# Layer-1 attention pipeline: its last six steps are re-scheduled on the scalar, tensor and vector engines with a shorter lag

A Trainium2 kernel in raw Bass, reviewed for correctness before it was run.

## The reference

~~~python
import numpy as np
import jax
import jax.numpy as jnp
def _softmax(x, axis=-1):
    return jax.nn.softmax(x, axis=axis)
def _gelu(x):
    return jax.nn.gelu(x, approximate=True)
def _silu(x):
    return jax.nn.silu(x)
def _sigmoid(x):
    return jax.nn.sigmoid(x)
def _layernorm(x, axis=-1, eps=1e-05):
    m = jnp.mean(x, axis=axis, keepdims=True)
    v = jnp.var(x, axis=axis, keepdims=True)
    return (x - m) / jnp.sqrt(v + eps)
def _scatter_add(tgt, idx, src, axis=0):
    return tgt.at[idx].add(src)
def _segment_sum(src, seg, n):
    return jax.ops.segment_sum(src, seg, n)
kernel_name = 'mk_gnn_resnorm_d2_gnn_r8_4a3870'
def setup_inputs(seed: int=0):
    np.random.seed(seed)
    _w = jnp.asarray
    def _rec_inputs():
        import jax
        import jax.numpy as jnp
        _gk = jax.random.key(seed)
        x = -0.000202 + 1 * jax.random.normal(jax.random.fold_in(_gk, 1), (12500, 64), jnp.float32)
        src = jax.random.randint(jax.random.fold_in(_gk, 2), (200000,), 0, 12500, jnp.int32)
        dst = jnp.minimum((12500 * jax.random.uniform(jax.random.fold_in(_gk, 3), (200000,)) ** 2.0).astype(jnp.int32), 99999)
        _o = jnp.argsort(dst, stable=True)
        src = src[_o]
        dst = dst[_o]
        edge_attr_32 = 0.000102155 + 1.00015 * jax.random.normal(jax.random.fold_in(_gk, 13), (200000, 32), jnp.float32)
        edge_type_8 = jax.random.randint(jax.random.fold_in(_gk, 15), (200000,), 0, 8, jnp.int32)
        return (x, src, dst, edge_attr_32, edge_type_8)
    x, src, dst, edge_attr_32, edge_type_8 = _rec_inputs()
    def _L0_gnn_setup():
        import jax, jax.numpy as jnp
        import numpy as np
        N_NODES = 12500
        N_EDGES = 125000
        N_GRAPHS = 16
        D_NODE = 64
        D_EDGE = 32
        D_GLOB = 32
        OUT_DIM = 64
        IN1 = 2 * D_NODE + D_EDGE + D_GLOB
        IN2 = D_NODE + OUT_DIM + D_GLOB
        key = jax.random.key(seed)
        ks = jax.random.split(key, 9)
        x = jax.random.normal(ks[0], (N_NODES, D_NODE), dtype=jnp.float32)
        edge_index = jax.random.randint(ks[1], (2, N_EDGES), 0, N_NODES, dtype=jnp.int64 if jax.config.jax_enable_x64 else jnp.int32)
        edge_attr = jax.random.normal(ks[2], (N_EDGES, D_EDGE), dtype=jnp.float32)
        u = jax.random.normal(ks[3], (N_GRAPHS, D_GLOB), dtype=jnp.float32)
        batch = jnp.sort(jax.random.randint(ks[4], (N_NODES,), 0, N_GRAPHS))
        W1 = jax.random.normal(ks[5], (IN1, OUT_DIM), dtype=jnp.float32) / np.sqrt(IN1)
        b1 = jnp.zeros((OUT_DIM,), dtype=jnp.float32)
        W2 = jax.random.normal(ks[6], (IN2, OUT_DIM), dtype=jnp.float32) / np.sqrt(IN2)
        b2 = jnp.zeros((OUT_DIM,), dtype=jnp.float32)
        return {'x': x, 'edge_index': edge_index, 'edge_attr': edge_attr, 'u': u, 'batch': batch, 'W1': W1, 'b1': b1, 'W2': W2, 'b2': b2}
    _L0_gnn_all = _L0_gnn_setup()
    _L0_gnn_in = {k: v for k, v in _L0_gnn_all.items() if k in ('u', 'W1', 'b1', 'W2', 'b2')}
    del _L0_gnn_all
    def _L1_gnn_setup():
        import jax, jax.numpy as jnp
        import numpy as np
        N_NODES = 6250
        N_EDGES = 100000
        IN_DIM = 64
        OUT_DIM = 64
        NUM_RELS = 8
        key = jax.random.key(seed)
        k1, k2, k3, k4, k5, k6 = jax.random.split(key, 6)
        h = jax.random.normal(k1, (N_NODES, IN_DIM), dtype=jnp.float32)
        fc_weight = jax.random.normal(k2, (NUM_RELS, IN_DIM, OUT_DIM), dtype=jnp.float32) * 0.1
        attn_weight = jax.random.normal(k3, (NUM_RELS, 2 * OUT_DIM, 1), dtype=jnp.float32) * 0.1
        src = jax.random.randint(k4, (N_EDGES,), 0, N_NODES, dtype=jnp.int32)
        dst = jax.random.randint(k5, (N_EDGES,), 0, N_NODES, dtype=jnp.int32)
        etype = jax.random.randint(k6, (N_EDGES,), 0, NUM_RELS, dtype=jnp.int32)
        return {'h': h, 'fc_weight': fc_weight, 'attn_weight': attn_weight, 'src': src, 'dst': dst, 'etype': etype}
    _L1_gnn_all = _L1_gnn_setup()
    _L1_gnn_in = {k: v for k, v in _L1_gnn_all.items() if k in ('fc_weight', 'attn_weight')}
    del _L1_gnn_all
    return {'x': x, 'src': src, 'dst': dst, 'edge_attr_32': edge_attr_32, 'edge_type_8': edge_type_8, 'L0_gnn_u': _L0_gnn_in['u'], 'L0_gnn_W1': _L0_gnn_in['W1'], 'L0_gnn_b1': _L0_gnn_in['b1'], 'L0_gnn_W2': _L0_gnn_in['W2'], 'L0_gnn_b2': _L0_gnn_in['b2'], 'L1_gnn_fc_weight': _L1_gnn_in['fc_weight'], 'L1_gnn_attn_weight': _L1_gnn_in['attn_weight']}
def reference(x, src, dst, edge_attr_32, edge_type_8, L0_gnn_u, L0_gnn_W1, L0_gnn_b1, L0_gnn_W2, L0_gnn_b2, L1_gnn_fc_weight, L1_gnn_attn_weight):
    import jax
    import jax.numpy as jnp
    def _L0_gnn_ref(x, edge_index, edge_attr, u, batch, W1, b1, W2, b2):
        import jax, jax.numpy as jnp
        import numpy as np
        N_NODES = 12500
        N_EDGES = 125000
        N_GRAPHS = 16
        D_NODE = 64
        D_EDGE = 32
        D_GLOB = 32
        OUT_DIM = 64
        IN1 = 2 * D_NODE + D_EDGE + D_GLOB
        IN2 = D_NODE + OUT_DIM + D_GLOB
        src = edge_index[0]
        dst = edge_index[1]
        u_per_node = u[batch]
        all_feat = jnp.concatenate([x[dst], x[src], edge_attr, u_per_node[dst]], axis=-1)
        msg = jax.nn.relu(all_feat @ W1 + b1)
        agg = jax.ops.segment_sum(msg, dst, num_segments=x.shape[0])
        node_in = jnp.concatenate([x, agg, u_per_node], axis=-1)
        return jax.nn.relu(node_in @ W2 + b2)
    def _L1_gnn_ref(h, fc_weight, attn_weight, src, dst, etype):
        import jax, jax.numpy as jnp
        import numpy as np
        N_NODES = 6250
        N_EDGES = 100000
        IN_DIM = 64
        OUT_DIM = 64
        NUM_RELS = 8
        N = h.shape[0]
        Z = jnp.einsum('ni,rio->nro', h, fc_weight)
        z_s = Z[src, etype]
        z_d = Z[dst, etype]
        aw = attn_weight[etype, :, 0]
        z2 = jnp.concatenate([z_s, z_d], axis=1)
        e = jax.nn.relu(jnp.sum(z2 * aw, axis=1))
        m = jax.ops.segment_max(e, dst, num_segments=N)
        ex = jnp.exp(e - m[dst])
        denom = jax.ops.segment_sum(ex, dst, num_segments=N)
        alpha = ex / denom[dst]
        h_out = jax.ops.segment_sum(alpha[:, None] * z_s, dst, num_segments=N)
        return h_out
    edge_index = jnp.stack([src, dst])
    batch0 = jnp.zeros((12500,), jnp.int32)
    x = _layernorm(x + _L0_gnn_ref(x, edge_index, edge_attr_32, L0_gnn_u, batch0, L0_gnn_W1, L0_gnn_b1, L0_gnn_W2, L0_gnn_b2), axis=-1)
    x = _layernorm(x + _L1_gnn_ref(x, L1_gnn_fc_weight, L1_gnn_attn_weight, src, dst, edge_type_8), axis=-1)
    return x
_drawn_inputs = setup_inputs
def setup_inputs(seed=0):
    import zlib
    import numpy as np
    out = dict(_drawn_inputs(seed))
    spreads = {'L0_gnn_b1': (0.0, 0.1), 'L0_gnn_b2': (0.0, 0.276)}
    factors = {}
    for name, (base, spread) in spreads.items():
        noise = np.random.default_rng([zlib.crc32(name.encode()), seed]).standard_normal(out[name].shape)
        drawn = base * np.exp(spread * noise) if base else spread * noise
        out[name] = jnp.asarray(drawn.astype(out[name].dtype))
    for name, factor in factors.items():
        out[name] = (out[name] * factor).astype(out[name].dtype)
    return out
~~~

## The kernel before

This version passed the check below.

Parts that the change does not touch are left out, as marked.

~~~python
import concourse.bass as bass
from concourse import mybir
from contextlib import ExitStack
import collections
F32 = mybir.dt.float32
BF16 = mybir.dt.bfloat16
I32 = mybir.dt.int32
ALU = mybir.AluOpType
ACT = mybir.ActivationFunctionType
AXX = mybir.AxisListType.X
P = 128
N = 12500
D = 64
DE = 32
R = 8
E = 200000
NB = -(-N // P)
NP = NB * P
NT = -(-E // P)
O = 8
TO = -(-NT // O)
EP = TO * O * P
NTP = TO * O
SO = -(-(NT + NB - 1) // (4 * O)) * 4
NS = SO * O
SC = NS // P
RT = 23
G = 4
WX = 4
PER = P // O
RING = RT * O
ZW = D + 3
DST_PAD = 16000
EPS = 1e-5
Q = 4
BEHIND = (O - 1 + NB - 1) // O
assert RT >= BEHIND + 5
assert NS >= NT + NB - 1 and NS % P == 0 and TO % Q == 0 and SO % Q == 0 and SO % G == 0
def take(e, sem, n=1):
    e.wait_ge(sem, n).then_inc(sem, -n)
# ... lines 41 to 46 left out
def bank(ctx, nc, name, shape, dtype=F32):
    t = ctx.enter_context(nc.psum_tensor(name, [P, 512 if dtype is F32 else 1024], dtype))
# ... lines 49 to 51 left out
    v = t[0:shape[0], 0:n]
    return v.rearrange("p (a b) -> p a b", b=shape[2]) if len(shape) == 3 else v
NQ = NB // 2
QC = 7
CHUNKS = [(q, q + QC) for q in range(0, NQ, QC)]
SCP = SC * P
# ... lines 58 to 80 left out
def phase_inputs(nc, A):
    with ExitStack() as ctx:
        sem = lambda n: ctx.enter_context(nc.semaphore(n))
        sb = lambda n, s, d: ctx.enter_context(nc.sbuf_tensor(n, s, d))
# ... lines 85 to 95 left out
        PART = [(0, 4), (4, QC)]
# ... lines 97 to 229 left out
def phase_order(nc, A):
    with ExitStack() as ctx:
        sem = lambda n: ctx.enter_context(nc.semaphore(n))
        sb = lambda n, s, d: ctx.enter_context(nc.sbuf_tensor(n, s, d))
# ... lines 234 to 289 left out
        def _(e):
            bad = descends(e, A, "or_pool")
            with e.If(bad > 0):
# ... lines 293 to 296 left out
                with e.Fori(0, NTP) as t:
                    take(e, s_pos)
                    for k, (col, to, at) in enumerate(((0, flat(A.dst_s), posi), (1, A.srcT_s.rearrange("p (t z) -> (p t) z", z=1), posT),
                                                       (2, flat(A.typ_s), posi), (2, A.typT_s.rearrange("p (t z) -> (p t) z", z=1), posT),
                                                       (None, A.ea_s, posi))):
                        src = ea[:, :] if col is None else A.or_col[:, col:col + 1]
                        e.indirect_dma_start(out=to, in_=src, in_offset=None,
                                             out_offset=bass.IndirectOffsetOnAxis(ap=at[:, 0:1], axis=0)).then_inc(s_sc[k], 16)
# ... lines 305 to 354 left out
        def _(e):
            bad = descends(e, A, "or_act")
            with e.If(bad > 0):
                with e.Fori(0, TO) as t:
                    take(e, s_ep)
                    e.copy(et[:, :, :], pe2[:, :, :]).then_inc(s_et, 1)
def weave(*streams):
    streams = list(streams)
    while streams:
# ... lines 364 to 368 left out
ECHO = 8
def echoes(e, ping, echo, first):
    for n in range(len(range(first, NT, 4))):
        e.wait_ge(ping, n + 1).then_inc(echo, 1)
        for k in range(ECHO - 1):
            e.sem_inc(echo, 1)
def gathers(e, A, ring, table, idx, s_g, landed, used, summed, ping=None, echo=None, first=NT, free={}):
    tiles = lambda s: min(NT - s * O, O)
    def counted(s):
        e.wait_ge(s_g[s % len(s_g)], 16 * sum(tiles(i) for i in range(s % len(s_g), s + 1, len(s_g))))
        e.sem_inc(landed, 1)
    for t in range(NT):
# ... lines 381 to 385 left out
        if s >= RT and j in (2, 4, 6):
            e.wait_ge(summed, O * (s - RT + BEHIND - 1) + j)
        if j % 4 == 1 and t > first:
            e.wait_ge(echo, ECHO * ((t - first) // 4 + 1))
# ... lines 390 to 401 left out
def phase_layer0(nc, A):
    QE, QO = 2, 3
    EARLY = 10 * O
    H = O // 2
    with ExitStack() as ctx:
        sem = lambda n: ctx.enter_context(nc.semaphore(n))
        sb = lambda n, s, d: ctx.enter_context(nc.sbuf_tensor(n, s, d))
        pb = lambda n, s: bank(ctx, nc, n, s)
        ring = sb("ring0", [P, RING, D], F32)
        OH = sb("oh0", [P, QO, O, P], F32)
        OHT = sb("oht0", [P, 2, O, P], BF16)
# ... lines 413 to 426 left out
        pM = ctx.enter_context(nc.psum_tensor("p0_m", [P, 4, 512], F32))
# ... lines 428 to 433 left out
        pI = ctx.enter_context(nc.psum_tensor("p0_i", [P, 512], F32))
# ... lines 435 to 442 left out
        pL = [pM[:, 1 + i, :].bitcast(BF16).rearrange("p (m k) -> p m k", k=P) for i in range(2)]
        pY = lambda g: pM[:, 3 if g % 2 == 0 else 0, :].rearrange("p (m k) -> p m k", k=P)
        A3v = A.A3[:, 0:NB, :].rearrange("p (q h) c -> p q h c", h=2)
        names = "oht c m0 m1 full pre msg s acc landed ping echo".split()
        S = {n: sem("l0_" + n) for n in names}
# ... lines 448 to 451 left out
        T = {n: sem("t_" + n) for n in ("dve count before middle low high typ val sq sel tab d0 rows rowt rowi table dh dl lt yt ys "
# ... lines 453 to 478 left out
        def _(e):
# ... lines 480 to 533 left out
            def relus(of):
                for s in range(QE):
                    attributes(s, of)
                for s in range(SO):
                    if s == 4:
                        e.wait_ge(T["zero"], 1)
                        e.dma_start(A.x1, A.x_in.rearrange("(b p) d -> p b d", p=P)).then_inc(A.s_x, 16)
                    if s % G == 0 and s + G < SO:
                        rows_loaded(e, A, drow, s_dr, S["oht"], s // G + 1)
                    if s and s + QE - 1 < SO:
                        attributes(s + QE - 1, of)
                    e.wait_ge(S["pre"], s + 1)
# ... lines 546 to 552 left out
        def _(e):
# ... lines 554 to 621 left out
            e.wait_ge(T["ys"], 4)
            for s in range(SO + 1):
                if s < SO:
                    e.reg_load(breg, A.brow[0:1, s * O:(s + 1) * O])
                    e.wait_ge(S["oht"], s + 1)
# ... lines 627 to 646 left out
        def _(e):
# ... lines 648 to 733 left out
            e.tensor_copy(iota, A.iota[:, 0:P]).then_inc(s_io, 1)
            def onehots(s):
                if s >= QO:
                    e.wait_ge(S["s"], s - QO + 1)
# ... lines 738 to 741 left out
                e.tensor_scalar(out=OHT[:, s % 2, :, :], in0=drow[:, s // G % 2, s % G, :, :], scalar1=A.kcol[:, 0:1], scalar2=None,
                                op0=ALU.is_equal).then_inc(S["oht"], 1)
            def summed(s, j):
                if s == 0 and j == 0:
                    e.wait_ge(T["zero"], 1)
# ... lines 747 to 766 left out
            e.wait_ge(s_io, 2)
            onehots(0)
            for s in range(SO + 2):
                if s + 1 < SO:
                    onehots(s + 1)
                if s < SO:
                    if s:
                        e.wait_ge(S["msg"], s)
# ... lines 775 to 777 left out
                if s >= 2:
                    e.reg_load(breg, A.brow[0:1, (s - 2) * O:(s - 1) * O])
                if s < SO:
                    e.reg_load(xreg, xrow[0:1, s, :])
                    e.reg_alu(landed, xreg[0], 0, ALU.max)
# ... lines 783 to 785 left out
                for j in range(O):
                    if s >= 2:
                        summed(s - 2, j)
                    if s < SO:
                        added(s, j)
def phase_mid(nc, A):
    NC = len(CHUNKS)
    LNB = 2 * QC
    ZR = 6
    T3 = [(0, 3), (3, 6), (6, 7)]
    with ExitStack() as ctx:
        sem = lambda n: ctx.enter_context(nc.semaphore(n))
        sb = lambda n, s, d: ctx.enter_context(nc.sbuf_tensor(n, s, d))
# ... lines 799 to 801 left out
        Y = sb("Y", [P, 2, LNB, D], F32)
        SQ = sb("SQ", [P, 2, LNB, D], F32)
# ... lines 804 to 817 left out
        pt = [bank(ctx, nc, f"q_t{k}", [P, 512]) for k in range(2)]
        pw = lambda i, h: (pz[1][h] if i == 1 else pw0[h])[:, 0:QC * D].rearrange("p (q d) -> p q d", d=D)
        turned = lambda k, n: pt[k % 2][:, 0:n * P].rearrange("p (q k) -> p q k", k=P)
        QS = [(0, 4), (4, QC)]
        pS = lambda k: pt[k][:, 3 * P:3 * P + (QS[k][1] - QS[k][0]) * 4 * R].rearrange("p (q c) -> p q c", c=4 * R)
        s_b2, s_pt, s_tc, s_w, s_o1, s_ln, s_sub, s_sq, s_var, s_root, s_x1 = (sem("mid_" + n) for n in (
            "b2 turned copied w2 o1 ln sub sq var root x1").split())
        s_ps, s_se, s_pp, s_zp, s_z, s_zv, s_za, s_cont, s_v = (sem("mid_" + n) for n in (
            "s s_copied parts zparts z zv za cont pool").split())
# ... lines 827 to 833 left out
        USES = [("agg", 0), ("agg", 1), ("agg", 2), ("x1", 0)]
# ... lines 835 to 838 left out
        def _(e):
            e.matmul(pz[0][0][:, 0:D], A.ones[0:1, :], A.b2row[0:1, :], start=True, stop=True).then_inc(s_b2, 1)
            def transposed(what, i, steps=(0, 1, 2)):
                n = use[what, i]
                for k in steps:
# ... lines 844 to 852 left out
                    for q in range(q0, q1):
                        b = i * LNB + 2 * q
                        src = (A.acc0 if what == "agg" else A.x1)[:, b:b + 2, :].rearrange("p b d -> p (b d)")
                        last = e.transpose(turned((3 * n + k) % 2, 3)[:, q - q0, :], src, A.ident[:, :])
                    last.then_inc(s_pt, 1)
            def hidden(i):
                e.wait_ge(s_tc, 3 * use["agg", i] + 3)
                e.wait_ge(A.s_xc[i], 48)
                if i >= 2:
                    e.wait_ge(s_o1, i - 1 if i == 2 else i)
                for q in range(QC):
                    for h in range(2):
# ... lines 865 to 869 left out
                last.then_inc(s_w, 1)
            def scores(i):
                e.wait_ge(s_tc, 3 * use["x1", i] + 3)
                if i == 0:
# ... lines 874 to 898 left out
            for i in range(NC):
                for q in range(QC):
                    projected(i, q)
                    if i == 0 and q == 1:
                        scores(0)
                    if q in (1, 2) and i + 3 < NC:
                        transposed("agg", i + 3, (0, 1) if q == 1 else (2,))
                    if q in (3, 4) and i + 1 < NC:
                        transposed("x1", i + 1, (0, 1) if q == 3 else (2,))
                    if q == 4 and i + 3 < NC:
                        hidden(i + 3)
                    if q == 5 and i + 1 < NC:
                        scores(i + 1)
        @block.scalar
        def _(e):
# ... lines 914 to 918 left out
            def copied(what, i, steps=(0, 1, 2)):
                n = use[what, i]
                to = aggT if what == "agg" else x1T
                if i >= 2:
                    if what == "agg":
                        e.wait_ge(s_w, i - 1)
                    else:
                        e.wait_ge(s_z, (i - 1) * QC)
                for k in steps:
                    q0, q1 = T3[k]
                    e.wait_ge(s_pt, 3 * n + k + 1)
                    e.copy(to[:, i % 2, q0:q1, :], turned((3 * n + k) % 2, q1 - q0)).then_inc(s_tc, 1)
            def squared(i):
                e.wait_ge(s_sub, i + 1)
# ... lines 933 to 952 left out
            for i in range(NC):
                for q in range(QC):
# ... lines 955 to 961 left out
                    if q in (1, 2) and i + 3 < NC:
                        copied("agg", i + 3, (0, 1) if q == 1 else (2,))
                    if q in (3, 4) and i + 1 < NC:
                        copied("x1", i + 1, (0, 1) if q == 3 else (2,))
                    if q == 4 and i + 2 < NC:
                        squared(i + 2)
# ... lines 968 to 972 left out
        def _(e):
# ... lines 974 to 993 left out
            def nodes(i):
# ... lines 995 to 1014 left out
                if i >= 2:
                    e.wait_ge(s_x1, i - 1)
                else:
                    e.wait_ge(s_root, 1)
                e.tensor_reduce(out=v, in_=SQ[:, i % 2, :, :], axis=AXX, op=ALU.add).then_inc(s_var, 1)
                yield
                e.wait_ge(s_root, i + 2)
                k = step(e.reciprocal(out=v, in_=v))
                yield
                e.wait_ge(s_ln, k)
                e.tensor_tensor(out=A.x1[:, blocks(i), :], in0=y, in1=over(v), op=ALU.mult).then_inc(s_x1, 1)
            first, second = nodes(0), nodes(1)
            for k in (0, 0, 0, 0, 0, 0, 0, 1, 1, 1, 1, 1, 1, 1):
                next((first, second)[k], None)
            for i in range(NC):
                ahead = nodes(i + 2) if i + 2 < NC else iter(())
                for q in range(QC):
                    n = i * QC + q
                    e.wait_ge(s_z, n + 1)
                    if n >= ZR:
                        e.wait_ge(s_zd[n % ZR], 16 * (n // ZR))
                    e.tensor_copy(Zst[:, n % ZR, 0, :, 0:D], rel(pz[n % 2][0])).then_inc(s_zv, 1)
                    if q != 4:
                        next(ahead, None)
                    if q == QC - 1:
                        next(ahead, None)
                    if n == 2 * QC - 1:
                        e.wait_ge(s_cont, 1)
                        e.tensor_tensor(out=same[:, :], in0=brf[:, 1:NS + 1], in1=brf[:, 0:NS], op=ALU.is_equal).then_inc(s_cont, 1)
        @block.gpsimd
        def _(e):
            done = Chain(e, s_v)
            done(e.memset(Zst[:, :, :, :, D:D + 1], 1.0))
            done(e.memset(Spt[:, :, :, :, 3:4], 0.0))
            done(e.memset(A.S23[:, NB:NB + 1, :], 0.0))
            done(e.memset(brf[:, 0:1], -1.0))
            e.tensor_copy(brf[:, 1:NS + 1], A.brow[0:1, :]).then_inc(s_cont, 1)
            for i in range(NC):
                S = Sst[:, i % 2, :, :, :].rearrange("p q h c -> p (q h) c")
                src, dst = S[:, :, 0:R].unsqueeze(3), S[:, :, R:2 * R]
                ps = lambda k: Spt[:, i % 2, :, :, k:k + 1]
                pd = lambda k: A.S23[:, blocks(i), k * R:(k + 1) * R]
                e.wait_ge(s_se, i + 1)
                if i >= 2:
                    e.wait_ge(s_zp, QC * (i - 1))
                e.tensor_copy(ps(0), src)
                done(e.tensor_copy(pd(0), dst))
                e.tensor_tensor(out=src, in0=src, in1=ps(0), op=ALU.subtract)
                done(e.tensor_tensor(out=dst, in0=dst, in1=pd(0), op=ALU.subtract))
                e.tensor_copy(ps(1), src)
                done(e.tensor_copy(pd(1), dst))
                e.tensor_tensor(out=ps(2), in0=src, in1=ps(1), op=ALU.subtract)
                done(e.tensor_tensor(out=pd(2), in0=dst, in1=pd(1), op=ALU.subtract))
                e.sem_inc(s_pp, 1)
                for q in range(QC):
                    n = i * QC + q
                    if n >= ZR:
                        e.wait_ge(s_zd[n % ZR], 16 * (n // ZR))
                    e.tensor_copy(Zst[:, n % ZR, :, :, D + 1:D + 3],
                                  Spt[:, i % 2, 2 * q:2 * q + 2, :, :].bitcast(F32)).then_inc(s_zp, 1)
        @block.sync
        def _(e):
            for i, (q0, q1) in enumerate(CHUNKS):
                if i % 2 == 0:
                    e.dma_start(xT[:, q0:q1, :], A.xTA_in[:, q0:q1, :]).then_inc(A.s_xc[i], 16)
            for n in range(NQ):
                if n == QC:
                    e.dma_start(A.idx1[:, :], A.ix1_d).then_inc(s_ix, 16)
                    e.dma_start(A.typ1[:, :], A.typ_d).then_inc(s_ix, 16)
                    e.dma_start(A.trow[0:1, :, :].rearrange("a (c s) w -> a c (s w)", c=SC), A.rows_d[:, P:2 * P].unsqueeze(0)).then_inc(s_ix, 16)
                if n == 3 * QC:
                    e.wait_ge(s_cont, 2)
                    e.dma_start(A.cont_d.rearrange("(a k) -> a k", a=1), same[:, :]).then_inc(A.s_x, 16)
                if n == 4 * QC:
                    e.wait_ge(A.s_x, 32)
                    e.dma_start(A.cont1[:, :], A.cont_d.partition_broadcast(P)).then_inc(s_ix, 16)
                e.wait_ge(s_zv, n + 1)
                e.wait_ge(s_za, n + 1)
                e.wait_ge(s_zp, n + 1)
                e.dma_start(Zv[:, 2 * n:2 * n + 2, :], Zst[:, n % ZR, :, :, :].rearrange("p b r c -> p b (r c)")).then_inc(s_zd[n % ZR], 16)
            for k in range(ZR):
                e.wait_ge(s_zd[k], 16 * len(range(k, NQ, ZR)))
            e.wait_ge(s_ix, 64)
def phase_layer1(nc, A):
    QO, QT, QV = 7, 5, 4
    with ExitStack() as ctx:
        sem = lambda n: ctx.enter_context(nc.semaphore(n))
        sb = lambda n, s, d: ctx.enter_context(nc.sbuf_tensor(n, s, d))
        pb = lambda n, s: bank(ctx, nc, n, s)
        ring = sb("ring1", [P, RING, ZW], F32)
        ring_s = ring[:, :, :].bitcast(BF16)
        OH = sb("oh1", [P, QO, O, P], BF16)
        OHT = sb("oht1", [P, QT, O, P], BF16)
        drow = sb("drow1", [P, 2, G, O, P], BF16)
        OHe = sb("ohe", [P, 2, O, P], F32)
        OHx = sb("ohx", [P, 2, O, P], F32)
        idx, typ, cont = A.idx1, A.typ1, A.cont1
        trow, xrow = A.trow, A.xrow
        TY = sb("ty", [P, 3, O, R], BF16)
        pr = sb("prod", [P, O, 3 * R], F32)
        ev = sb("ev", [P, QV, O], F32)
        ms = sb("mslot", [P, O], F32)
        mr = sb("mrun", [P, QV * O + 1], F32)
        m3 = sb("m3", [P, 2, O, 3], BF16)
        rem = sb("mrem", [P, O], F32)
        fd = sb("fd", [P, QV, O], F32)
        ff = sb("ff", [P, QV, O], F32)
        md = sb("md", [P, O], F32)
        ed = sb("ed", [P, 2, O], F32)
        ex = sb("ex", [P, 2, O], F32)
        pX = ctx.enter_context(nc.psum_tensor("p1_x", [P, O, P], F32))
        pE = pb("p1_e", [P, O, 3 * R])
        iota = pb("p1_iota", [P, P])
        p_s = [[ctx.enter_context(nc.psum_tensor(f"p1_s{i}{h}", [P, 512], F32)) for h in range(2)] for i in range(2)]
        pS = [[t[:, 0:4 * (D + 1)].rearrange("p (j c) -> p j c", c=D + 1) for t in pair] for pair in p_s]
        pB = [pair[1][:, 512 - 3 * O:512].rearrange("p (j c) -> p j c", c=3) for pair in p_s]
        names = "oht e ev ohe x m3 b ed ohx s0 s acc dve ex ty landed".split()
        S = {n: sem("l1_" + n) for n in names}
        s_g = [sem(f"l1_g{q}") for q in range(4)]
        s_dr = [sem(f"l1_dr{q}") for q in range(2)]
        s_io = sem("l1_io")
        block = ctx.enter_context(nc.Block())
        @block.sync
        def _(e):
            for g in range(SO // G):
                rows_loaded(e, A, drow, s_dr, S["oht"], g)
        @block.gpsimd
        def _(e):
            gathers(e, A, ring, A.Ztab, idx, s_g, S["landed"], S["s"], S["acc"])
        @block.scalar
        def _(e):
            def weights(s):
                r, o = s % QV, s % 2
                e.wait_ge(S["ed"], s + 1)
                e.activation(ex[:, o, :], ed[:, o, :], ACT.Exp).then_inc(S["ex"], 1)
                e.activation(ff[:, r, :], fd[:, r, :], ACT.Exp)
                e.wait_ge(S["ex"], s + 1)
                for j in range(O):
                    ins = e.activation(OHx[:, o, j, :], OH[:, s % QO, j, :], ACT.Copy, scale=ex[:, o, j:j + 1])
                ins.then_inc(S["ohx"], 1)
            def scored(s):
                e.wait_ge(S["ev"], s + 1)
                for j in range(O):
                    ins = e.activation(OHe[:, s % 2, j, :], OH[:, s % QO, j, :], ACT.Relu, scale=ev[:, s % QV, j:j + 1])
                ins.then_inc(S["ohe"], 1)
            for s in range(SO + 2):
                if s < SO:
                    scored(s)
                if s >= 2:
                    weights(s - 2)
        @block.tensor
        def _(e):
            breg = [e.alloc_register(f"l1pb{j}") for j in range(O)]
            treg = [e.alloc_register(f"l1pt{j}") for j in range(O)]
            ureg = [e.alloc_register(f"l1pu{j}") for j in range(O)]
            xreg = e.alloc_register("l1px")
            landed = e.alloc_register("l1pn")
            def scores(s):
                e.reg_load(breg, A.brow[0:1, s * O:(s + 1) * O])
                e.reg_load(treg, trow[0:1, s, :])
                e.reg_load(xreg, xrow[0:1, s, 0:1])
                e.reg_alu(landed, xreg, 0, ALU.max)
                e.wait_ge(S["oht"], s + 1)
                if s:
                    e.wait_ge(S["ev"], s)
                for j in range(O):
                    b = e.snap(breg[j], min_val=0, max_val=NB)
                    e.matmul(pE[:, j, :], OHT[:, s % QT, j, :], A.S23[:, bass.ds(b, 1), :], start=True, stop=False)
                    if j == 0:
                        e.wait_ge(S["landed"], e.snap(landed, min_val=1, max_val=TO))
                    t = e.snap(treg[j], min_val=0, max_val=RING - 1)
                    part = ring_s[:, bass.ds(t, 1), 2 * D + 2:2 * D + 5].rearrange("p a i -> p (a i)")
                    last = e.matmul(pE[:, j, :], A.ident_h[:, :], part.unsqueeze(2).to_broadcast([P, 3, R]), start=False, stop=True)
                last.then_inc(S["e"], 1)
            def turned(s):
                e.wait_ge(S["ohe"], s + 1)
                for j in range(O):
                    last = e.transpose(pX[:, j, :], OHe[:, s % 2, j, :], A.ident[:, :])
                last.then_inc(S["x"], 1)
            def spread(s):
                e.wait_ge(S["m3"], s + 1)
                for j in range(O):
                    last = e.matmul(pB[s % 2][:, j, :], OHT[:, s % QT, j, :], m3[:, s % 2, j, :], start=True, stop=True)
                last.then_inc(S["b"], 1)
            def summed(s, h):
                if h == 0:
                    e.reg_load(ureg, trow[0:1, s, :])
                    e.wait_ge(S["ohx"], s + 1)
                for j in range(4 * h, 4 * h + 4):
                    t = e.snap(ureg[j], min_val=0, max_val=RING - 1)
                    last = e.matmul(pS[s % 2][h][:, j % 4, :], OHx[:, s % 2, j, :], ring[:, bass.ds(t, 1), 0:D + 1], start=True, stop=True)
                last.then_inc(S["s" if h else "s0"], 1)
            scores(0)
            for s in range(SO + 3):
                if 1 <= s <= SO:
                    turned(s - 1)
                if s + 1 < SO:
                    scores(s + 1)
                if s >= 3:
                    summed(s - 3, 0)
                if 1 <= s <= SO:
                    spread(s - 1)
                if s >= 3:
                    summed(s - 3, 1)
        @block.vector
        def _(e):
            done = Chain(e, S["dve"])
            breg = [e.alloc_register(f"l1vb{j}") for j in range(O)]
            e.tensor_copy(iota, A.iota[:, 0:P]).then_inc(s_io, 1)
            done(e.memset(mr[:, :], 0.0))
            done(e.memset(A.acc1[:, :, :], 0.0))
            count = collections.Counter()
            def step(ins):
                count["dve"] += 1
                ins.then_inc(S["ty"], 1)
            def stepped():
                e.wait_ge(S["ty"], count["dve"])
            def onehots(s):
                e.tensor_tensor(out=OH[:, s % QO, :, :], in0=iota.unsqueeze(1).to_broadcast([P, O, P]),
                                in1=A.dstl[:, s * O:(s + 1) * O].unsqueeze(2).to_broadcast([P, O, P]), op=ALU.is_equal)
                e.tensor_tensor(out=TY[:, s % 3, :, :], in0=iota[:, 0:R].unsqueeze(1).to_broadcast([P, O, R]),
                                in1=typ[:, s * O:(s + 1) * O].unsqueeze(2).to_broadcast([P, O, R]), op=ALU.is_equal)
                e.wait_ge(s_dr[s // G % 2], 16 * (s // G // 2 + 1))
                e.tensor_scalar(out=OHT[:, s % QT, :, :], in0=drow[:, s // G % 2, s % G, :, :], scalar1=A.kcol[:, 0:1], scalar2=None,
                                op0=ALU.is_equal).then_inc(S["oht"], 1)
            def scores(s):
                e.wait_ge(S["e"], s + 1)
                e.wait_ge(S["oht"], s + 1)
                step(e.tensor_tensor(out=pr[:, :, :].rearrange("p s (a r) -> p s a r", r=R),
                                     in0=pE.rearrange("p s (a r) -> p s a r", r=R),
                                     in1=TY[:, s % 3, :, :].unsqueeze(2).to_broadcast([P, O, 3, R]), op=ALU.mult))
                stepped()
                e.tensor_reduce(out=ev[:, s % QV, :], in_=pr[:, :, :], axis=AXX, op=ALU.add).then_inc(S["ev"], 1)
            def maxima(s):
                r = s % QV
                run, last = mr[:, r * O + 1:(r + 1) * O + 1], mr[:, r * O:(r + 1) * O]
                now = cont[:, s * O:(s + 1) * O]
                part = lambda i: m3[:, s % 2, :, i:i + 1]
                if r == 0:
                    step(e.tensor_copy(mr[:, 0:1], mr[:, QV * O:QV * O + 1]))
                e.wait_ge(S["x"], s + 1)
                step(e.tensor_reduce(out=ms[:, :], in_=pX[:, :, :], axis=AXX, op=ALU.max))
                yield
                stepped()
                step(e.tensor_tensor_scan(out=run, data0=now, data1=ms[:, :], initial=mr[:, r * O:r * O + 1], op0=ALU.mult, op1=ALU.max))
                yield
                stepped()
                step(e.tensor_copy(part(0), run.unsqueeze(2)))
                step(e.tensor_tensor(out=fd[:, r, :], in0=last, in1=now, op=ALU.mult))
                yield
                stepped()
                step(e.tensor_tensor(out=rem[:, :].unsqueeze(2), in0=run.unsqueeze(2), in1=part(0), op=ALU.subtract))
                step(e.tensor_tensor(out=fd[:, r, :], in0=fd[:, r, :], in1=run, op=ALU.subtract))
                yield
                stepped()
                step(e.tensor_copy(part(1), rem[:, :].unsqueeze(2)))
                yield
                stepped()
                e.tensor_tensor(out=part(2), in0=rem[:, :].unsqueeze(2), in1=part(1), op=ALU.subtract).then_inc(S["m3"], 1)
            def sums(s):
                e.reg_load(breg, A.brow[0:1, s * O:(s + 1) * O])
                for j in range(O):
                    if j == 0:
                        e.wait_ge(S["s0"], s + 1)
                    elif j == 4:
                        e.wait_ge(S["s"], s + 1)
                    if s or j:
                        e.wait_ge(S["acc"], s * O + j)
                    b = e.snap(breg[j], min_val=0, max_val=NB)
                    acc = A.acc1[:, bass.ds(b, 1), :]
                    e.scalar_tensor_tensor(out=acc, in0=acc, scalar=ff[:, s % QV, j:j + 1], in1=pS[s % 2][j // 4][:, j % 4:j % 4 + 1, :],
                                           op0=ALU.mult, op1=ALU.add).then_inc(S["acc"], 1)
                    yield
            def shifted(s):
                e.wait_ge(S["b"], s + 1)
                step(e.tensor_reduce(out=md[:, :], in_=pB[s % 2], axis=AXX, op=ALU.add))
                stepped()
                e.scalar_tensor_tensor(out=ed[:, s % 2, :], in0=ev[:, s % QV, :], scalar=0.0, in1=md[:, :],
                                       op0=ALU.max, op1=ALU.subtract).then_inc(S["ed"], 1)
            e.wait_ge(s_io, 1)
            onehots(0)
            onehots(1)
            for s in range(SO + 4):
                if s < SO:
                    scores(s)
                if s + 2 < SO:
                    onehots(s + 2)
                weave(*([maxima(s - 1)] if 1 <= s <= SO else []), *([sums(s - 4)] if s >= 4 else []))
                if 2 <= s < SO + 2:
                    shifted(s - 2)
def phase_out(nc, A):
    LNB = 14
    CH = NB // LNB
    with ExitStack() as ctx:
        sem = lambda n: ctx.enter_context(nc.semaphore(n))
        sb = lambda n, s, d: ctx.enter_context(nc.sbuf_tensor(n, s, d))
        Y = sb("Yo", [P, NB, D], F32)
        SQ = sb("SQo", [P, 2, LNB, D], F32)
        den = sb("den", [P, NB, 1], F32)
        mean = bank(ctx, nc, "po_mean", [P, CH, LNB])
        rstd = bank(ctx, nc, "po_rstd", [P, CH, LNB])
        var = sb("var_o", [P, CH, LNB], F32)
        s_raw, s_y, s_mean, s_sub, s_sq, s_var, s_root, s_rs, s_out, s_oa, s_od = (sem("out_" + n) for n in (
            "raw y mean sub sq var root rstd out out_act dma").split())
        HV = 8
        block = ctx.enter_context(nc.Block())
        LAST = N - (NB - 1) * P
        sl = lambda i: slice(i * LNB, (i + 1) * LNB)
        over = lambda st: st.unsqueeze(2).to_broadcast([P, LNB, D])
        @block.gpsimd
        def _(e):
            e.wait_ge(s_mean, 2)
            for i in range(1, CH):
                e.tensor_tensor(out=Y[:, sl(i), :], in0=A.acc1[:, sl(i), 0:D], in1=den[:, sl(i), :].to_broadcast([P, LNB, D]),
                                op=ALU.mult).then_inc(s_raw, 1)
                e.wait_ge(s_raw, i)
                e.tensor_tensor(out=Y[:, sl(i), :], in0=Y[:, sl(i), :], in1=A.x1[:, sl(i), :], op=ALU.add).then_inc(s_y, 1)
        @block.vector
        def _(e):
            e.tensor_scalar(out=den[:, :, :], in0=A.acc1[:, 0:NB, D:D + 1], scalar1=1e-20, scalar2=None, op0=ALU.max).then_inc(s_mean, 1)
            e.wait_ge(s_mean, 1)
            e.reciprocal(out=den[:, :, :], in_=den[:, :, :]).then_inc(s_mean, 1)
            e.wait_ge(s_mean, 2)
            e.tensor_tensor(out=Y[:, sl(0), :], in0=A.acc1[:, sl(0), 0:D], in1=den[:, sl(0), :].to_broadcast([P, LNB, D]),
                            op=ALU.mult).then_inc(s_mean, 1)
            e.wait_ge(s_mean, 3)
            e.tensor_tensor(out=Y[:, sl(0), :], in0=Y[:, sl(0), :], in1=A.x1[:, sl(0), :], op=ALU.add).then_inc(s_mean, 1)
            def centred(i):
                if i:
                    e.wait_ge(s_y, i)
                else:
                    e.wait_ge(s_mean, 4)
                e.tensor_reduce(out=mean[:, i, :], in_=Y[:, sl(i), :], axis=AXX, op=ALU.add).then_inc(s_mean, 1)
            def subtracted(i):
                e.wait_ge(s_mean, i + 5)
                e.scalar_tensor_tensor(out=Y[:, sl(i), :], in0=over(mean[:, i, :]), scalar=-1.0 / D, in1=Y[:, sl(i), :],
                                       op0=ALU.mult, op1=ALU.add).then_inc(s_sub, 1)
            def varied(i):
                e.wait_ge(s_sq, i + 1)
                e.tensor_reduce(out=var[:, i, :], in_=SQ[:, i % 2, :, :], axis=AXX, op=ALU.add).then_inc(s_var, 1)
            def inverted(i):
                e.wait_ge(s_root, i + 1)
                e.reciprocal(out=rstd[:, i, 0:HV], in_=var[:, i, 0:HV]).then_inc(s_rs, 1)
                e.reciprocal(out=var[:, i, HV:], in_=var[:, i, HV:]).then_inc(s_rs, 1)
            def scaled(i):
                e.wait_ge(s_rs, 2 * i + 1)
                of = slice(i * LNB, i * LNB + HV)
                e.tensor_tensor(out=A.x1[:, of, :], in0=Y[:, of, :], in1=rstd[:, i, 0:HV].unsqueeze(2).to_broadcast([P, HV, D]),
                                op=ALU.mult).then_inc(s_out, 1)
            centred(0)
            subtracted(0)
            for i in range(CH):
                if i + 1 < CH:
                    centred(i + 1)
                varied(i)
                if i + 1 < CH:
                    subtracted(i + 1)
                inverted(i)
                scaled(i)
        @block.scalar
        def _(e):
            def squared(i):
                e.wait_ge(s_sub, i + 1)
                if i >= 2:
                    e.wait_ge(s_var, i - 1)
                e.activation(SQ[:, i % 2, :, :], Y[:, sl(i), :], ACT.Square).then_inc(s_sq, 1)
            def rooted(i):
                e.wait_ge(s_var, i + 1)
# ... lines 1383 to 1406 left out
def build(nc, A):
    with ExitStack() as ctx:
        sb = lambda n, s, d, c=ctx: c.enter_context(nc.sbuf_tensor(n, s, d))
# ... lines 1410 to 1432 left out
        A.wrow = A.tabs[32:33, :].rearrange("a (s j) -> a s j", j=O)
        A.xrow = A.tabs[64:65, 0:SO * WX].rearrange("a (s w) -> a s w", w=WX)
        A.dstl = sb("dstl", [P, NS], BF16)
        A.XA = sb("XA", [P, (NB + 1) * (2 * D + 1)], F32)
# ... lines 1437 to 1440 left out
        A.s_typ = ctx.enter_context(nc.semaphore("typ_loaded"))
        A.s_xc = [ctx.enter_context(nc.semaphore(f"x_chunk{i}")) for i in range(len(CHUNKS))]
        A.s_x = ctx.enter_context(nc.semaphore("x_loaded"))
# ... lines 1444 to 1457 left out
def kernel(**inputs):
# ... lines 1459 to 1462 left out
    A = Arrays()
    feed = {}
    def give(attr, a, dt):
# ... lines 1466 to 1468 left out
        setattr_[attr] = nc.dram_tensor("in_" + attr, a.shape, dt, kind="ExternalInput").ap()
# ... lines 1470 to 1497 left out
    dr = lambda n, s, d: nc.dram_tensor(n, s, d, kind="Internal").ap()
# ... lines 1499 to 1511 left out
    A.out = nc.dram_tensor("out_x", (N, D), F32, kind="ExternalOutput").ap()
# ... lines 1513 to 1515 left out
~~~

## The change

The layer-1 edge loop runs a software pipeline in which the weighted sums trail the scores by three to four steps, so its end is a long drain. The change splits each engine's loop at `END = SO - 6`. Below that point the old order stays. From there on, `shifted` and `weights` come first in a step and `summed`/`sums` run one step earlier, with one catch-up step at `END`, so the vector and tensor loops each finish one trip sooner.

~~~diff
--- before.py
+++ after.py
@@ -1096,8 +1096,9 @@
                 e.wait_ge(s_zd[k], 16 * len(range(k, NQ, ZR)))
             e.wait_ge(s_ix, 64)
 def phase_layer1(nc, A):
     QO, QT, QV = 7, 5, 4
+    END = SO - 6
     with ExitStack() as ctx:
         sem = lambda n: ctx.enter_context(nc.semaphore(n))
         sb = lambda n, s, d: ctx.enter_context(nc.sbuf_tensor(n, s, d))
         pb = lambda n, s: bank(ctx, nc, n, s)
@@ -1157,11 +1158,13 @@
                 for j in range(O):
                     ins = e.activation(OHe[:, s % 2, j, :], OH[:, s % QO, j, :], ACT.Relu, scale=ev[:, s % QV, j:j + 1])
                 ins.then_inc(S["ohe"], 1)
             for s in range(SO + 2):
+                if s >= END:
+                    weights(s - 2)
                 if s < SO:
                     scored(s)
-                if s >= 2:
+                if 2 <= s < END:
                     weights(s - 2)
         @block.tensor
         def _(e):
             breg = [e.alloc_register(f"l1pb{j}") for j in range(O)]
@@ -1204,19 +1207,33 @@
                     t = e.snap(ureg[j], min_val=0, max_val=RING - 1)
                     last = e.matmul(pS[s % 2][h][:, j % 4, :], OHx[:, s % 2, j, :], ring[:, bass.ds(t, 1), 0:D + 1], start=True, stop=True)
                 last.then_inc(S["s" if h else "s0"], 1)
             scores(0)
-            for s in range(SO + 3):
-                if 1 <= s <= SO:
+            for s in range(END):
+                if s:
+                    turned(s - 1)
+                scores(s + 1)
+                if s >= 3:
+                    summed(s - 3, 0)
+                if s:
+                    spread(s - 1)
+                if s >= 3:
+                    summed(s - 3, 1)
+            for s in range(END, SO + 2):
+                if s <= SO:
                     turned(s - 1)
                 if s + 1 < SO:
                     scores(s + 1)
-                if s >= 3:
-                    summed(s - 3, 0)
-                if 1 <= s <= SO:
+                if s == END:
+                    for h in range(2):
+                        summed(s - 3, h)
+                if s < SO:
+                    summed(s - 2, 0)
+                if s <= SO:
                     spread(s - 1)
-                if s >= 3:
-                    summed(s - 3, 1)
+                if s >= SO:
+                    summed(s - 2, 0)
+                summed(s - 2, 1)
         @block.vector
         def _(e):
             done = Chain(e, S["dve"])
             breg = [e.alloc_register(f"l1vb{j}") for j in range(O)]
@@ -1293,16 +1310,25 @@
                                        op0=ALU.max, op1=ALU.subtract).then_inc(S["ed"], 1)
             e.wait_ge(s_io, 1)
             onehots(0)
             onehots(1)
-            for s in range(SO + 4):
+            for s in range(END):
+                scores(s)
+                onehots(s + 2)
+                weave(*([maxima(s - 1)] if s else []), *([sums(s - 4)] if s >= 4 else []))
+                if s >= 2:
+                    shifted(s - 2)
+            for s in range(END, SO + 3):
+                if s < SO + 2:
+                    shifted(s - 2)
                 if s < SO:
                     scores(s)
                 if s + 2 < SO:
                     onehots(s + 2)
-                weave(*([maxima(s - 1)] if 1 <= s <= SO else []), *([sums(s - 4)] if s >= 4 else []))
-                if 2 <= s < SO + 2:
-                    shifted(s - 2)
+                if s == END:
+                    for _ in sums(s - 4):
+                        pass
+                weave(*([maxima(s - 1)] if s <= SO else []), sums(s - 3))
 def phase_out(nc, A):
     LNB = 14
     CH = NB // LNB
     with ExitStack() as ctx:
~~~

## The check

The check is the build for the chip, then a run in the instruction-level simulator with its race detector on. The run must end, and the outputs must be finite and agree with the reference within bounds. The ways it can end:

A. it passes
B. a data race: two accesses to the same memory (SBUF, PSUM or DRAM) that nothing orders, a PSUM bank conflict among them
C. a semaphore race: a wait that different increments can meet, or an increment or clear that is not ordered with a wait and can change what the wait sees
D. deadlock or hang: instructions wait on each other for ever, whether the build finds the cycle, the simulator stops, or the run times out
E. NaN or inf turns up in an output or on the way
F. wrong values: finite, but they differ from the reference by more than the check allows
G. a read of memory that was never written or still holds another tile's data, or an access out of bounds
H. the build refuses the kernel: no space, an operand or instruction that the hardware rules do not allow, or a check of the builder such as low-precision accumulation
I. the chip stops the program with an error

## The review, before the run

Numbers: NB = 98, NT = 1563, SO = 208, END = 202. Slots are QO = 7, QT = 5, QV = 4. `pS`, `OHx`, `ed` and `m3` each have two.

**Coverage.** Vector: `sums(197)` at trip 201, then 198 and 199 at trip 202, up to `sums(207)` at 210. `shifted` ends with 207 at trip 209, and `maxima(207)` is at 208. Tensor: `summed(198)` at 201, 199 and 200 at 202, 207 at 209. `turned`, `scores` and `spread` all reach 207. Scalar: `weights(207)` at 209. Every stage runs 208 times, and each semaphore keeps one producing engine in order.

**Deadlock.** At trip 202, `shifted(200)` needs `spread(200)`, which is in tensor trip 201. `scores(203)` needs `ev` at 203, which vector posts before any sums. `sums(199)` needs `summed(199,1)`, which precedes `spread(201)`. Later trips wait only on work already issued. No cycle found.

**Safe slots.**
- OH: `onehots(s+2)` reuses slot s-5, and `sums(s-5)` has already waited through `s` and `ohx`.
- OHT: slot s-3 is released by `shifted(s-3)`.
- `ff`: shifted(s) still follows a sums that waited on the end of sums(s-4).
- `ed[0]` at `shifted(200)`: `spread(200)` follows `summed(198,0)`, which waited for `weights(198)`.
- `pX`: `spread(s-2)` precedes `turned(s-1)` on the tensor engine.
- `pE` is guarded by `ev`. The ring and `landed` logic is unchanged.

**`pS` at the seam.** Tensor never waits on `acc`. Reuse of `pS[s % 2]` was protected because `shifted(s)`, which posts `ed`, came after `sums(s-2)` on vector. The chain is `ed`, `weights(s)`, `ohx`, `summed(s)`.

In the steady tail this still holds, because `sums(s-2)` is one trip earlier. At END it does not. Vector trip 202 runs `shifted(200)`, `scores(202)`, `onehots(204)`, and only then `for _ in sums(s - 4)`, which is `sums(198)`.

Tensor trip 202 runs `summed(199,0/1)` and then `summed(200,0)`, whose wait is `e.wait_ge(S["ohx"], s + 1)` = 201. That needs only `weights(200)`, hence only `shifted(200)`.

So `summed(200,0)` writes `pS[0][0]` while `sums(198)` j = 0..3 may still read those same bytes. The other tensor waits do not help: `ev` 203 and `oht` 204 are both posted before `sums(198)`. The gather's `acc` wait behind `landed` reaches at most about 8·184+6, far below 198·8.

`summed(200,1)` is safe, since `spread(201)` waits for `maxima(201)`, which follows the drain.

**`OHx` at the seam.** `weights(200)` rewrites `OHx[:, 0]`. It knows only that `spread(200)` finished. Tensor trip 201 issues `summed(198,0)`, `spread(200)`, `summed(198,1)`, so the reads of `OHx[:, 0, 4:8]` by `summed(198,1)` are unordered against the scalar writes. Formerly `sums(198)` waited for `S["s"]` before `shifted(200)`.

**Bank sharing.** `pB` sits in the last 24 columns of `pair[1]`, the bank that holds `pS[..][1]`.
- At the seam, `shifted(200)` reads `pB[0]` after `b` = 201, while `summed(198,1)` is the next writer of that same bank.
- In the whole tail, `weave` pairs `maxima(s-1)` with `sums(s-3)`, which have the same parity; the old pair was s-1 with s-4. If the weave alternates, `m3` is posted before `sums` j = 5..7, so `spread(s-1)` writes the bank that vector is still reading.

The Trainium skill page "PSUM — Partial Sum Buffer" says two engines in one bank and quadrant collide even at disjoint columns.

**Numerics, shapes, build.** The arithmetic, tiles and allocations are unchanged. Order of accumulation is preserved by `acc`.

**Least trusted place.** Trip END, where `shifted(s - 2)` comes before `sums(s - 4)` on vector while tensor already issues `summed(s - 2, 0)`. Several pairs there have nothing to order them.

Chances: A 5%, B 89%, C 1%, D 2%, E 0.5%, F 1.5%, G 0.5%, H 0.3%, I 0.2%.

Forecast: B

## The result

The version failed with a data race.

~~~text
PsumBankConflict: PSUM bank conflict (core 0): DVE READ(p1_s01) and the earlier PE WRITE(p1_s01) both use PSUM bank 5, partitions 0-31, and nothing orders them: the earlier instruction is PE instruction #12929 and engine DVE is only synchronized with PE instructions through #12925. Two engines may not access one 2048-byte PSUM bank within the same 32-partition quadrant at the same time, reads included and whether or not their bytes overlap (here partitions 0-127 on PE and 0-127 on DVE): the bank is one single-ported RAM per partition and the hardware does not arbitrate. On trn2 the NEFF runs to completion and NRT reports TRAINIUM_NC_ERROR_TYPE_PSUM_COLLISION (NRT_EXEC_COMPLETED_WITH_ERR, code 1004), a colliding read can return corrupted data and a colliding Activation or DVE write is mostly dropped; measured for every pairing of a PE write, an Activation read or write and a DVE read or write in one block, clean across quadrants and across banks. Order the two with a semaphore wait, or put them on different banks. (neuron-cc's scheduler fences such pairs, in a pass concourse does not run; Tile serializes the accesses to each PSUM bank.)
Prior Instruction I-141335 :  PE Matmult out=[dt.float32@p1_s01_set+195:[[512, 128], [1, 65]]] in=[dt.float32@ring1_set:R[PE_tmp_141333][[12328, 128], [1, 65]], dt.float32@ohx_set+896:[[2048, 128], [1, 128]]] start_tensor_calc=True stop_tensor_calc=True tile_size=(128, 128) tile_position=(0, 0)  update:S[l1_s]++1
Current Instruction I-168074 : DVE TensorReduce wait:S[l1_b]>=201 out=[dt.float32@md_set:[[8, 128], [1, 8]]] in=[dt.float32@p1_s01_set+488:[[512, 128], [3, 8], [1, 3]]] op=AluOpType.add axis=AxisListType.X  update:S[l1_ty]++1
~~~

## The repair

A later version passed the same check. Against the failing version:

~~~diff
--- before.py
+++ after.py
@@ -1118,23 +1118,26 @@
         mr = sb("mrun", [P, QV * O + 1], F32)
         m3 = sb("m3", [P, 2, O, 3], BF16)
         rem = sb("mrem", [P, O], F32)
         fd = sb("fd", [P, QV, O], F32)
         ff = sb("ff", [P, QV, O], F32)
         md = sb("md", [P, O], F32)
         ed = sb("ed", [P, 2, O], F32)
         ex = sb("ex", [P, 2, O], F32)
         pX = ctx.enter_context(nc.psum_tensor("p1_x", [P, O, P], F32))
-        pE = pb("p1_e", [P, O, 3 * R])
+        p_e = ctx.enter_context(nc.psum_tensor("p1_e", [P, 512], F32))
+        pE = p_e[:, 0:O * 3 * R].rearrange("p (a b) -> p a b", b=3 * R)
         iota = pb("p1_iota", [P, P])
         p_s = [[ctx.enter_context(nc.psum_tensor(f"p1_s{i}{h}", [P, 512], F32)) for h in range(2)] for i in range(2)]
         pS = [[t[:, 0:4 * (D + 1)].rearrange("p (j c) -> p j c", c=D + 1) for t in pair] for pair in p_s]
         pB = [pair[1][:, 512 - 3 * O:512].rearrange("p (j c) -> p j c", c=3) for pair in p_s]
+        pBE = p_e[:, O * 3 * R:O * 3 * R + 3 * O].rearrange("p (j c) -> p j c", c=3)
+        spreads = lambda s: pB[s % 2] if s < END - 1 else pBE
         names = "oht e ev ohe x m3 b ed ohx s0 s acc dve ex ty landed".split()
         S = {n: sem("l1_" + n) for n in names}
         s_g = [sem(f"l1_g{q}") for q in range(4)]
         s_dr = [sem(f"l1_dr{q}") for q in range(2)]
         s_io = sem("l1_io")
         block = ctx.enter_context(nc.Block())
         @block.sync
         def _(e):
             for g in range(SO // G):
@@ -1191,19 +1194,19 @@
                 last.then_inc(S["e"], 1)
             def turned(s):
                 e.wait_ge(S["ohe"], s + 1)
                 for j in range(O):
                     last = e.transpose(pX[:, j, :], OHe[:, s % 2, j, :], A.ident[:, :])
                 last.then_inc(S["x"], 1)
             def spread(s):
                 e.wait_ge(S["m3"], s + 1)
                 for j in range(O):
-                    last = e.matmul(pB[s % 2][:, j, :], OHT[:, s % QT, j, :], m3[:, s % 2, j, :], start=True, stop=True)
+                    last = e.matmul(spreads(s)[:, j, :], OHT[:, s % QT, j, :], m3[:, s % 2, j, :], start=True, stop=True)
                 last.then_inc(S["b"], 1)
             def summed(s, h):
                 if h == 0:
                     e.reg_load(ureg, trow[0:1, s, :])
                     e.wait_ge(S["ohx"], s + 1)
                 for j in range(4 * h, 4 * h + 4):
                     t = e.snap(ureg[j], min_val=0, max_val=RING - 1)
                     last = e.matmul(pS[s % 2][h][:, j % 4, :], OHx[:, s % 2, j, :], ring[:, bass.ds(t, 1), 0:D + 1], start=True, stop=True)
                 last.then_inc(S["s" if h else "s0"], 1)
@@ -1298,41 +1301,41 @@
                     if s or j:
                         e.wait_ge(S["acc"], s * O + j)
                     b = e.snap(breg[j], min_val=0, max_val=NB)
                     acc = A.acc1[:, bass.ds(b, 1), :]
                     e.scalar_tensor_tensor(out=acc, in0=acc, scalar=ff[:, s % QV, j:j + 1], in1=pS[s % 2][j // 4][:, j % 4:j % 4 + 1, :],
                                            op0=ALU.mult, op1=ALU.add).then_inc(S["acc"], 1)
                     yield
             def shifted(s):
                 e.wait_ge(S["b"], s + 1)
-                step(e.tensor_reduce(out=md[:, :], in_=pB[s % 2], axis=AXX, op=ALU.add))
+                step(e.tensor_reduce(out=md[:, :], in_=spreads(s), axis=AXX, op=ALU.add))
                 stepped()
                 e.scalar_tensor_tensor(out=ed[:, s % 2, :], in0=ev[:, s % QV, :], scalar=0.0, in1=md[:, :],
                                        op0=ALU.max, op1=ALU.subtract).then_inc(S["ed"], 1)
             e.wait_ge(s_io, 1)
             onehots(0)
             onehots(1)
             for s in range(END):
                 scores(s)
                 onehots(s + 2)
                 weave(*([maxima(s - 1)] if s else []), *([sums(s - 4)] if s >= 4 else []))
                 if s >= 2:
                     shifted(s - 2)
             for s in range(END, SO + 3):
+                if s == END:
+                    for _ in sums(s - 4):
+                        pass
                 if s < SO + 2:
                     shifted(s - 2)
                 if s < SO:
                     scores(s)
                 if s + 2 < SO:
                     onehots(s + 2)
-                if s == END:
-                    for _ in sums(s - 4):
-                        pass
                 weave(*([maxima(s - 1)] if s <= SO else []), sums(s - 3))
 def phase_out(nc, A):
     LNB = 14
     CH = NB // LNB
     with ExitStack() as ctx:
         sem = lambda n: ctx.enter_context(nc.semaphore(n))
         sb = lambda n, s, d: ctx.enter_context(nc.sbuf_tensor(n, s, d))
         Y = sb("Yo", [P, NB, D], F32)
         SQ = sb("SQo", [P, 2, LNB, D], F32)
~~~

## Which parts matter

Each of these was run through the same check:

- the repair without its part at lines 1307 to 1307 (from `step(e.tensor_reduce(out=md[:, :], in_=pB[s % 2], axis=AXX, op=ALU.add`) of the failing version: passed the check
- only the part of the repair at lines 1321 to 1321 (from `if s < SO + 2:`) of the failing version: failed with a data race ("RaceCondition: Single-core race (core 0) / READ(XA) without proper synchronization with prior op WRITE(XA) which is DVE instruction #9279, but this READ is only synchronized with DVE instructions through #9274. / Prior Instruction I-168198 : DVE TensorScalarPtr out=[dt.float32@XA_set:R[DVE_tmp_168196][[12771, 128], [1, 65]]] in=[dt.float32@XA_set:R[DVE_tmp_168196][[12771, 128], [1, 65]], dt.float32@ff_set+16:[[32, 128], [1, 1]], dt.float32@p1_s00_set:[[512, 128], [1, 65]]] op0=AluOpType.mult reverse0=False op1=AluOpType.add reverse1=False apply_transpose")
- the repair without its part at lines 1327 to 1329 (from `if s == END:`) of the failing version: failed with a data race ("RaceCondition: Single-core race (core 0) / READ(XA) without proper synchronization with prior op WRITE(XA) which is DVE instruction #9279, but this READ is only synchronized with DVE instructions through #9274. / Prior Instruction I-168198 : DVE TensorScalarPtr out=[dt.float32@XA_set:R[DVE_tmp_168196][[12771, 128], [1, 65]]] in=[dt.float32@XA_set:R[DVE_tmp_168196][[12771, 128], [1, 65]], dt.float32@ff_set+16:[[32, 128], [1, 1]], dt.float32@p1_s00_set:[[512, 128], [1, 65]]] op0=AluOpType.mult reverse0=False op1=AluOpType.add reverse1=False apply_transpose")
- only the part of the repair at lines 1127 to 1127 (from `pE = pb("p1_e", [P, O, 3 * R])`) of the failing version: failed with a data race, as before
- only the part of the repair at lines 1327 to 1329 (from `if s == END:`) of the failing version: failed with a data race, as before
- the repair without its part at lines 1200 to 1200 (from `last = e.matmul(pB[s % 2][:, j, :], OHT[:, s % QT, j, :], m3[:, s % 2,`) of the failing version: failed with a data race, as before

## Why

**The failing pair.** With `SO` = 208, `END` is 202. The reader waits for `S[l1_b]>=201`. In `shifted` that wait is `e.wait_ge(S["b"], s + 1)`, so this is `shifted(200)`, issued at vector trip 202. It reads `pB[0]`, which is columns 488 to 511 of `p1_s01`.

The writer is the matmul at `p1_s01` + 195 that posts `l1_s`. Since 195 = 3·65, and `ohx` + 896 = 7·128 in slot 0, it is `j` = 7 of a `summed(s, 1)` with even `s`.

Tensor trip 201 issues `turned(200)`, `scores(202)`, `summed(198,0)`, `spread(200)`, `summed(198,1)`. The four matmuls after the last one of `spread(200)` account for #12926 to #12929. So #12925 posts `b` = 201, and #12929 ends `summed(198,1)`.

**Why nothing orders them.** Before the change, trip 202 ran `sums(198)` in the `weave`, then `shifted(200)`. `sums` holds `e.wait_ge(S["s"], s + 1)` at `j == 4`, and that wait put #12929 before the read.

The change moves `shifted(s - 2)` to the head of the trip and leaves `for _ in sums(s - 4)` behind `scores` and `onehots`. Only `b` = 201 then protects the read, and `summed(198,1)` comes after it on the tensor engine. The bytes are disjoint, but the bank is the same.

**A second fault in the tail.** The shorter lag pairs `maxima(s-1)` with `sums(s-3)`, which have equal parity. The old pair was `s-1` with `s-4`. Once `m3` is posted, `spread(s-1)` writes `pB` in the bank from which `sums(s-3)`, if the `weave` alternates, still takes `j` = 5..7.

The run without line 1200 keeps `spread` on `pB`, and it still fails with a data race. Its text is not printed. By the code the pair should be this one, because the early drain already orders `shifted(200)`.

**The repair.**
- Lines 1321 and 1327 to 1329 belong together: `sums(198)` moves ahead of `shifted(200)`, which restores the wait on `S["s"]`. This is real ordering, not silence. By the code it also orders `summed(200,0)` and `weights(200)`, which now follow `sums(198)` through `ed`.
- Deleting the old drain alone leaves `shifted(200)` exposed, and that run failed as before.
- Adding the new drain while keeping the old one issues `sums(198)` twice. The second copy's waits on `acc` are already met, so two runs report `READ(XA)`. The prior write there has `ff` + 16 (198 % 4 = 2, `j` = 0) and `p1_s00`. This new report is the product of a half repair.
- For `s` ≥ 201, `spreads` places the small product in `p1_e`, columns 192 to 215. By the code its uses there are ordered: `spread(t-1)` waits for `m3`, which follows `scores(t)` on vector. `scores(t+2)` on tensor waits for `ev`, which follows `shifted(t-1)`.
- Line 1127 only makes room for that, and alone it changes nothing.

**Line 1307.** The repair without it passed. `shifted` then reads `pB` for `s` ≥ 201, while `spread` writes `pBE`. By the code those columns still hold the products of steps 199 and 200, so the maxima are stale. The line is needed for correct values, even though this check does not see its absence. For the race, the read side is harmless there: `sums(s-2)` already waited for its bank's writer, and the next writer follows `ed`.

**Not settled.** Why stale maxima stay within the bounds is not shown. Nor is whether the `pS[0][0]` or `OHx` pairs would have been reported by themselves. The drain move without the bank move, and the bank move without the drain move, were not run.

## On a chip

It can do harm on a chip if the two instructions overlap in time. The Trainium skill page "PSUM — Partial Sum Buffer" reports that a TensorE write and a VectorE read in one bank and quadrant raise `PSUM_COLLISION` (status 1004), even at disjoint columns, and that colliding reads mostly return wrong data, which here would enter `md`. This kernel was not run on a chip, so how often the two meet is not known.

## The review in hindsight

The forecast was right, and the review named the reported pair: "`shifted(200)` reads `pB[0]` after `b` = 201, while `summed(198,1)` is the next writer of that same bank." The deciding step was listing tensor trip 201 in issue order and noticing that `sums(198)`, the holder of the wait on `S["s"]`, had moved behind `shifted(200)`. Its tail finding, that `maxima(s-1)` and `sums(s-3)` now share parity, agrees with the bank move and with the failure of the run that left `spread` on `pB`.

There is one real weakness in emphasis. The lead argument and the closing "Least trusted place" rest on `summed(s - 2, 0)` overwriting `pS[0][0]`, a pair that no printed message reports. The pair that fired needs a shorter chain: four matmuls after the one that posts `b`, in the same bank. It stands as one bullet under bank sharing.

## What to carry to other kernels

When a pipeline stage is moved ahead of another on the same engine, list the waits the passed stage performed, because later instructions may have relied on them without a wait of their own. When the lag between two stages changes by one, recompute the parity of every double-buffered PSUM bank, and count by bank and quadrant, not by columns. If a drain is moved, delete the old copy, since its semaphore waits will already be met. A passing check does not show that a line is unneeded: here a version that by the code reads stale values also passed.
